# Vision transformer layer with folded patch embedding, attention and GELU feed-forward

A Trainium2 kernel in raw Bass, and a series of changes to it. Each change is traced through the code, then its result is given.

The kernel embeds 128 images in eight groups of 16, normalises the tokens, runs twelve-head attention in two steps of eight images per group, and finishes with an output projection, a second normalisation and a GELU feed-forward. PE does every matrix product and transpose into eight named PSUM banks. ScalarE evacuates transposes, adds biases and computes exponentials and GELU, while VectorE does statistics, softmax, the residual adds and the value bias. GpSimd computes inverse roots and residual biases, and the sync queue loads groups and places the values through DRAM into `vbd`. Each engine walks its own software-pipelined loop over `i`, and counted semaphores such as `pe_t1`, `act_pt` and `dve_val` are what order one engine against another.

## The inputs

The reference program's inputs, by name, type and shape:

~~~text
x: float32 [128, 3, 64, 64]
cls_tok: float32 [1, 1, 192]
L0_tok_proj_weight: float32 [192, 3, 32, 32]
L0_tok_proj_bias: float32 [192]
L0_tok_pinv: float32 [256, 1024]
L0_attn_w_qkv: float32 [192, 576]
L0_attn_b_qkv: float32 [576]
L0_attn_w_out: float32 [192, 192]
L0_attn_b_out: float32 [192]
L0_ffn_in_weight: float32 [768, 192]
L0_ffn_in_bias: float32 [768]
L0_ffn_out_weight: float32 [768, 192]
~~~

## The kernel

This version passes the check below.

~~~python
from contextlib import ExitStack
import concourse.bass as bass
from concourse import mybir
F32 = mybir.dt.float32
F32R = mybir.dt.float32r
ALU = mybir.AluOpType
ACT = mybir.ActivationFunctionType
AX = mybir.AxisListType
P = 128
E = 192
EH = E // 2
HEADS, DK = 12, 16
HH = HEADS // 2
B, C, PIX = 128, 3, 256
OLD = 1024
NP, NT = 16, 17
GB = 16
G = B // GB
GT = GB * NP
TILES = GT // P
CW = 2 * GB
QT = GB * NT
QW = QT + 32 - NT
SB = 8
STEPS = GB // SB
HK = HH * NT
HID = 768
HC = HID // P
XC = C * PIX // P
OC = OLD // P
EPS = 1e-5
SCALE = DK ** -0.5
WARM = 2
def vit_tower(nc, xt, wt, pinvt, pbias, cls, wqkv, bqkv, bv, wout, bout, win, bin_, w2, ident, hmask, v_dram, vcls_dram,
              out_p, out_c):
    with ExitStack() as ctx:
        def sb(name, shape, dt=F32):
            return ctx.enter_context(nc.sbuf_tensor(name, shape, dt))
        def pb(name):
            return ctx.enter_context(nc.psum_tensor(name, [P, 512], F32))
        def sem(name):
            return ctx.enter_context(nc.semaphore(name))
        wt_s = sb("wt_s", [P, OC, C * E])
        pinv_s = sb("pinv_s", [P, OC, PIX])
        wf = sb("wf", [P, 2, C, E])
        wqkv_raw = sb("wqkv_raw", [P, 3, 3 * E])
        wqkv_hi = sb("wqkv_hi", [P, 3, 3 * E], F32R)
        wqkv_lo = sb("wqkv_lo", [P, 2, 3 * E], F32R)
        win_hi = sb("win_hi", [P, 3, HID], F32R)
        win_lo = sb("win_lo", [P, 2, HID], F32R)
        bqkv_s = sb("bqkv_s", [EH, 6])
        wout_s = sb("wout_s", [EH, 2, E])
        bin_s = sb("bin_s", [P, HC])
        w2_s = sb("w2_s", [P, HC, E])
        pbias_s = sb("pbias_s", [P, E])
        bout_s = sb("bout_s", [P, E])
        bv_s = sb("bv_s", [P, E])
        id_s = sb("id_s", [P, P])
        id_r = sb("id_r", [P, P], F32R)
        mask_s = sb("mask_s", [EH, HH])
        mhalf = sb("mhalf", [P, TILES + 1])
        x_s = sb("x_s", [P, 2, XC, GT])
        h_s = sb("h_s", [P, TILES, E])
        hcls = sb("hcls", [P, E])
        hb_s = sb("hb_s", [P, 4, TILES, E])
        hbcls = sb("hbcls", [P, E])
        st = sb("st", [P, 2, TILES + 1, 6])
        mv = sb("mv", [P, 2, TILES + 1, 2])
        ve = sb("ve", [P, 2, TILES + 1])
        rstd = sb("rstd", [P, 2, TILES + 1])
        xn1 = sb("xn1", [P, TILES, E])
        xn2 = sb("xn2", [P, TILES + 1, E])
        xs1 = sb("xs1", [P, TILES, 2, E], F32R)
        xs2 = sb("xs2", [P, TILES + 1, 2, E], F32R)
        xT1 = sb("xT1", [P, 3, GT + CW], F32R)
        xT2 = sb("xT2", [P, 3, GT + P], F32R)
        qT = sb("qT", [EH, 2, 2, QW])
        kT = sb("kT", [EH, 2, QT])
        v_tok = sb("v_tok", [P, TILES, E])
        vcls = sb("vcls", [CW, E])
        kbd = sb("kbd", [EH, 2, 2, GB, HK])
        vbd = sb("vbd", [HK, 2, GB, 2, EH])
        ssub = sb("ssub", [P, 2, HEADS * NT])
        pexp = sb("pexp", [P, 2, HEADS * NT])
        smax = sb("smax", [P, 2 * HEADS])
        ssum = sb("ssum", [P, 2 * HEADS])
        rinv = sb("rinv", [P, 2 * HEADS])
        pT = sb("pT", [HK, 2, 2, 2, P])
        cx = sb("cx", [P, 2, E])
        cT = sb("cT", [EH, 2, 2, GT])
        cTc = sb("cTc", [EH, 2, B])
        h2 = sb("h2", [P, 2, TILES, E])
        h2c = sb("h2c", [P, E])
        win_raw = wt_s[:, 0:4, :].rearrange("p a b -> p (a b)").rearrange("p (c h) -> p c h", c=3)
        gl = wt_s[:, 4:8, :].rearrange("p a b -> p (a b)").rearrange("p (c h) -> p c h", c=HC)
        os_ = sb("os", [P, 2, TILES, E])
        osc = sb("osc", [P, E])
        d_ps = [pb("d0"), pb("d1"), pb("d2"), pb("d3")]
        s_ps, a_ps = pb("s_ps"), pb("a_ps")
        v_ps = [pb("v0"), pb("v1")]
        fold_ps = [s_ps, a_ps, v_ps[0], v_ps[1]]
        def qkv_bank(p, f):
            return d_ps[(2, 3, 0 if p else 1)[f]]
        def half_bank(p, f, m):
            bank = (s_ps, a_ps)[f] if p == 0 and m == 1 else qkv_bank(p, f)
            return bank[:, 0:GT + CW] if p == 0 else bank[:, m * GT:(m + 1) * GT]
        def attn_bank(s):
            return v_ps[0] if s == 1 else a_ps
        def turn_bank(p, t):
            return (v_ps[t] if p >= 2 else d_ps[t + 2 * p])
        def ffn_bank(g, f):
            if g == G - 3 and f == 2:
                return v_ps[1]
            return d_ps[(3, 2 if g == G - 2 else 0, 1)[f]]
        w_in = [sem(f"w_in{k}") for k in range(OC)]
        x_in = [sem("x_in0"), sem("x_in1")]
        cls_in, small_in, wqkv_in, late_in, win_in = map(sem, ("cls_in", "small_in", "wqkv_in", "late_in", "win_in"))
        v_in = [sem("v_in0"), sem("v_in1")]
        v_stored, vcls_stored, vcls_in = map(sem, ("v_stored", "vcls_stored", "vcls_in"))
        out_done = [sem("out_done0"), sem("out_done1"), sem("out_done2")]
        pe_fold, pe_embed, pe_t1, pe_qk, pe_v, pe_s, pe_pt, pe_pv, pe_ct, pe_o, pe_t2, pe_f1, pe_f2 = map(sem, (
            "pe_fold", "pe_embed", "pe_t1", "pe_qk", "pe_v", "pe_s", "pe_pt", "pe_pv", "pe_ct", "pe_o", "pe_t2",
            "pe_f1", "pe_f2"))
        pe_cls_t = sem("pe_cls_t")
        act_x1, act_qk, act_exp, act_pt, act_ct, act_x2, act_g, act_hi1, act_hi2, act_w = map(sem, (
            "act_x1", "act_qk", "act_exp", "act_pt", "act_ct", "act_x2", "act_g", "act_hi1", "act_hi2", "act_w"))
        act_cls_x, act_cls_hi = map(sem, ("act_cls_x", "act_cls_hi"))
        dve_fold, dve_h, dve_xn, dve_lo, dve_k, dve_val, dve_sub, dve_cx, dve_h2, dve_xn2, dve_lo2, dve_out = map(sem, (
            "dve_fold", "dve_h", "dve_xn", "dve_lo", "dve_k", "dve_val", "dve_sub", "dve_cx", "dve_h2", "dve_xn2",
            "dve_lo2", "dve_out"))
        dve_ve, dve_chain, dve_cls_xn, dve_cls_lo, dve_cls_val, dve_init, dve_w = map(sem, (
            "dve_ve", "dve_chain", "dve_cls_xn", "dve_cls_lo", "dve_cls_val", "dve_init", "dve_w"))
        pool_rstd, pool_hb, pool_zero, pool_w = map(sem, ("pool_rstd", "pool_hb", "pool_zero", "pool_w"))
        ITER = range(-2, G + 1)
        order = [("cls", 0)]
        for i in ITER:
            if i >= 1:
                order.append(("ln2", i - 1))
            if i == G - 1:
                order.append(("early", 0))
            if i + 2 < G:
                order.append(("ln1", i + 2))
        nth = {what: n + 1 for n, what in enumerate(order)}
        block = ctx.enter_context(nc.Block())
        @block.sync
        def _(sp):
            def load_x(g):
                if g >= 2:
                    sp.wait_ge(pe_embed, TILES * (g - 1))
                sp.dma_start(x_s[:, g % 2], xt[g]).then_inc(x_in[g % 2], 16)
            for k in range(OC):
                sp.dma_start(wt_s[:, k], wt[:, k]).then_inc(w_in[k], 16)
                if k % 2 == 0:
                    sp.dma_start(pinv_s[:, k:k + 2], pinvt[:, k:k + 2]).then_inc(w_in[k], 16)
            load_x(0)
            load_x(1)
            sp.wait_ge(dve_cls_val, 1)
            sp.dma_start(vcls_dram, vcls[:]).then_inc(vcls_stored, 16)
            sp.wait_ge(pool_zero, 1)
            sp.wait_ge(vcls_stored, 16)
            for h in range(HH):
                sp.dma_start(vbd[h * NT + NP:h * NT + NT, :, :, :, h * DK:(h + 1) * DK].rearrange(
                    "p r b f d -> p (r b f) d"), vcls_dram.rearrange(
                        "i (f d) -> (i f) d", f=2)[:, h * DK:(h + 1) * DK].unsqueeze(0)).then_inc(vcls_in, 16)
            def place_v(g):
                sp.wait_ge(dve_val, g + 1)
                sp.dma_start(v_dram[g].rearrange("(t p) e -> p t e", p=P), v_tok[:]).then_inc(v_stored, 16)
                if g >= 2:
                    sp.wait_ge(pe_pv, STEPS * (g - 1))
                sp.wait_ge(v_stored, 16 * (g + 1))
                for h in range(HH):
                    for hf in range(2):
                        at = hf * EH + h * DK
                        sp.dma_start(vbd[h * NT:h * NT + NP, g % 2, :, hf, h * DK:(h + 1) * DK],
                                     v_dram[g].rearrange("(b t) e -> t b e", t=NP)[:, :, at:at + DK]
                                     ).then_inc(v_in[g % 2], 16)
            sp.wait_ge(pe_fold, 4)
            sp.dma_start(win_raw, win).then_inc(win_in, 16)
            for dst, src in ((wout_s[:], wout), (bin_s[:], bin_), (w2_s[:], w2)):
                sp.dma_start(dst, src).then_inc(late_in, 16)
            load_x(2)
            load_x(3)
            place_v(0)
            for i in range(G + 2):
                if i >= 2:
                    sp.wait_ge(dve_out, TILES * (i - 1))
                    sp.dma_start(out_p[i - 2], os_[:, i % 2]).then_inc(out_done[i % 2], 16)
                if i + 4 < G:
                    load_x(i + 4)
                if i + 1 < G:
                    place_v(i + 1)
            sp.wait_ge(dve_out, TILES * G + 1)
            sp.dma_start(out_c, osc[:]).then_inc(out_done[2], 16)
            sp.wait_ge(out_done[0], 16 * (G // 2))
            sp.wait_ge(out_done[1], 16 * (G // 2))
            sp.wait_ge(out_done[2], 16)
        @block.tensor
        def _(pe):
            def mm(out, lhsT, rhs, start, stop):
                return pe.matmul(out, lhsT, rhs, start=start, stop=stop)
            def split_product(out, hi, lo, cols, xT, n):
                mm(out, hi[:, 0, cols], xT[:, 0, 0:n], True, False)
                mm(out, lo[:, 0, cols], xT[:, 0, 0:n], False, False)
                mm(out, lo[0:E - P, 1, cols], xT[0:E - P, 1, 0:n], False, False)
                mm(out, hi[:, 1, cols], xT[:, 1, 0:n], False, False)
                return mm(out, hi[:, 2, cols], xT[:, 2, 0:n], False, True)
            def fold(k):
                pe.wait_ge(w_in[k], 32 if k % 2 == 0 else 16)
                for ph in range(2):
                    for n in range(2):
                        last = mm(fold_ps[2 * ph + n][:, 0:288], pinv_s[:, k, ph * P:(ph + 1) * P],
                                  wt_s[:, k, n * 288:(n + 1) * 288], k == 0, k == OC - 1)
                        if k == OC - 1:
                            last.then_inc(pe_fold, 1)
            def embed(g, t, bank):
                if t == 0:
                    pe.wait_ge(x_in[g % 2], 16 * (g // 2 + 1))
                for c in range(XC):
                    last = mm(bank[:, 0:E], x_s[:, g % 2, c, t * P:(t + 1) * P], wf[:, c % 2, c // 2, :],
                              c == 0, c == XC - 1)
                last.then_inc(pe_embed, 1)
            def turn(bank, xs, t):
                src = xs[:, t].rearrange("p a e -> p (a e)")
                for c in range(3):
                    last = pe.transpose(bank[:, c * P:(c + 1) * P].bitcast(F32R), src[:, c * P:(c + 1) * P], id_r[:, :])
                return last
            def project_v(bank, t, at):
                cols, tok = slice(2 * E, 3 * E), slice(t * P, (t + 1) * P if t < TILES else GT + CW)
                out = bank[0:tok.stop - tok.start, at:at + E]
                x0, x1, x2 = (xT1[:, c, tok] for c in range(3))
                mm(out, x0, wqkv_hi[:, 0, cols], True, False)
                mm(out, x0, wqkv_lo[:, 0, cols], False, False)
                mm(out, xT1[0:E - P, 1, tok], wqkv_lo[0:E - P, 1, cols], False, False)
                mm(out, x1, wqkv_hi[:, 1, cols], False, False)
                return mm(out, x2, wqkv_hi[:, 2, cols], False, True)
            def project(g, f):
                n = GT + (CW if g == 0 else 0)
                for m in range(2):
                    last = split_product(half_bank(g, f, m)[0:EH, :], wqkv_hi, wqkv_lo,
                                         slice(f * E + m * EH, f * E + (m + 1) * EH), xT1, n)
                return last
            def scores(s):
                g = s // STEPS
                pe.wait_ge(dve_k, g + 1)
                pe.wait_ge(act_qk, 2 * g + 2)
                if s >= 1:
                    pe.wait_ge(dve_sub, s)
                for tl in range(2):
                    for j in range(4):
                        b = (s % STEPS) * SB + tl * 4 + j
                        for hf in range(2):
                            last = mm(s_ps[32 * j:32 * j + 32, tl * 204 + hf * HK:tl * 204 + (hf + 1) * HK],
                                      qT[:, g % 2, hf, b * NT:b * NT + 32], kbd[:, g % 2, hf, b, :], True, True)
                last.then_inc(pe_s, 1)
            def p_transposes(s):
                pe.wait_ge(act_exp, s + 1)
                if s >= 2:
                    pe.wait_ge(act_ct, s)
                for tl in range(2):
                    for hf in range(2):
                        last = pe.transpose(attn_bank(s)[0:HK, (tl * 2 + hf) * P:(tl * 2 + hf + 1) * P],
                                            pexp[:, tl, hf * HK:(hf + 1) * HK], id_s[:, :])
                last.then_inc(pe_pt, 1)
            def pv(s):
                g = s // STEPS
                pe.wait_ge(act_pt, s + 1)
                if s % STEPS == 0:
                    pe.wait_ge(v_in[g % 2], 16 * 2 * HH * (g // 2 + 1))
                if s == 0:
                    pe.wait_ge(vcls_in, 16 * HH)
                for tl in range(2):
                    for hf in range(2):
                        for j in range(4):
                            last = mm(attn_bank(s)[32 * j:32 * j + 32, tl * E + hf * EH:tl * E + (hf + 1) * EH],
                                      pT[:, s % 2, tl, hf, 32 * j:32 * j + 32],
                                      vbd[:, g % 2, (s % STEPS) * SB + tl * 4 + j, hf, :], True, True)
                last.then_inc(pe_pv, 1)
            def c_transposes(s):
                pe.wait_ge(dve_cx, s + 1)
                for tl in range(2):
                    for hf in range(2):
                        last = pe.transpose(attn_bank(s)[0:EH, (hf * 2 + tl) * P:(hf * 2 + tl + 1) * P],
                                            cx[:, tl, hf * EH:(hf + 1) * EH], id_s[:, :])
                last.then_inc(pe_ct, 1)
            def out_proj(bank, lhs, t):
                for kc in range(2):
                    last = mm(bank[:, 0:E], lhs[:, kc, t * P:(t + 1) * P], wout_s[:, kc, :], kc == 0, kc == 1)
                last.then_inc(pe_o, 1)
            def ffn1(bank, f):
                for m in range(2):
                    last = split_product(bank[:, m * GT:(m + 1) * GT], win_hi, win_lo,
                                         slice((2 * f + m) * P, (2 * f + m + 1) * P), xT2, GT)
                last.then_inc(pe_f1, 1)
            def ffn2(bank, t):
                for c in range(HC):
                    last = mm(bank[:, 0:E], gl[:, c, t * P:(t + 1) * P], w2_s[:, c, :], c == 0, c == HC - 1)
                last.then_inc(pe_f2, 1)
            pe.wait_ge(dve_init, 1)
            for n in range(WARM):
                mm(d_ps[3][0:EH, :], cT[:, 0, 0, 0:EH], cT[:, 0].rearrange("p h t -> p (h t)"), True, True)
            for k in range(4):
                fold(k)
            pe.wait_ge(dve_cls_lo, 1)
            turn(d_ps[0], xs1, 0).then_inc(pe_cls_t, 1)
            fold(4)
            fold(5)
            pe.wait_ge(act_cls_x, 1)
            pe.wait_ge(dve_w, 1)
            project_v(d_ps[2], TILES, 0).then_inc(pe_v, 1)
            fold(6)
            fold(7)
            pe.wait_ge(dve_fold, 4)
            def project_group(p, f):
                pe.wait_ge(act_x1, p + 1)
                if f < 2 and p == 0:
                    pe.wait_ge(dve_h, 2 * TILES)
                if f < 2 and p >= 3:
                    pe.wait_ge(dve_out, TILES * (p - 2))
                if f == 2 and p >= 2:
                    pe.wait_ge(dve_h2, TILES * (p - 1))
                if f < 2:
                    project(p, f).then_inc(pe_qk, 1)
                else:
                    for t in range(TILES):
                        last = project_v(qkv_bank(p, f), t, t * E)
                    last.then_inc(pe_v, 1)
            def embed_group(a, t):
                if a >= 3:
                    pe.wait_ge(dve_h2, TILES * (a - 3) + t + 1)
                if a == 0:
                    pe.wait_ge(dve_cls_val, 1)
                if a == 2 and t == 1:
                    pe.wait_ge(dve_val, 1)
                embed(a, t, d_ps[t + (2 if a == 1 else 0)])
            def turn_group(p):
                pe.wait_ge(dve_lo, p + 1)
                if p == 0:
                    pe.wait_ge(dve_h, TILES)
                if p == 1:
                    pe.wait_ge(act_qk, 2)
                if p >= 3:
                    pe.wait_ge(act_x2, p - 2)
                turn(turn_bank(p, 0), xs1, 0)
                turn(turn_bank(p, 1), xs1, 1).then_inc(pe_t1, 1)
            def second_ffn(e, t):
                if t == 0:
                    pe.wait_ge(act_g, 3 * e + 3)
                ffn2(d_ps[2 + t], t)
            for a in range(2):
                for t in range(TILES):
                    embed_group(a, t)
            turn_group(0)
            for f in (2, 1, 0):
                project_group(0, f)
            for i in range(G):
                prj, emb, fin = i + 1 < G, i + 2 < G, i >= 1
                p, a, d = i + 1, i + 2, i - 1
                s0, s1 = STEPS * i, STEPS * i + 1
                if i == 0:
                    embed_group(a, 0)
                    embed_group(a, 1)
                    turn_group(p)
                scores(s0)
                if i == 0:
                    project_group(p, 1)
                    pe.wait_ge(dve_h, TILES * a + 1)
                    project_group(p, 2)
                    p_transposes(s0)
                    scores(s1)
                    project_group(p, 0)
                    pv(s0)
                    p_transposes(s1)
                    pv(s1)
                    continue
                if i == 1:
                    c_transposes(s0 - 2)
                    c_transposes(s0 - 1)
                if prj and i >= 2:
                    turn_group(p)
                if 2 <= i < G - 1:
                    second_ffn(i - 2, 0)
                    second_ffn(i - 2, 1)
                if i == G - 1:
                    ffn1(ffn_bank(i - 2, 2), 2)
                if d == 0:
                    pe.wait_ge(late_in, 16 * 3)
                pe.wait_ge(act_ct, STEPS * (d + 1))
                pe.wait_ge(act_g, 3 * d - (1 if i == G - 1 else 0))
                out_proj(d_ps[0], cT[:, d % 2], 0)
                out_proj(d_ps[1], cT[:, d % 2], 1)
                if i == 1:
                    turn_group(p)
                p_transposes(s0)
                if emb:
                    embed_group(a, 0)
                elif prj:
                    project_group(p, 1)
                pv(s0)
                scores(s1)
                if emb:
                    embed_group(a, 1)
                elif prj:
                    project_group(p, 2)
                else:
                    second_ffn(i - 2, 0)
                if emb:
                    pe.wait_ge(dve_lo2, d + 1)
                    turn(v_ps[0], xs2, 0)
                    turn(v_ps[1], xs2, 1).then_inc(pe_t2, 1)
                c_transposes(s0)
                if not emb:
                    pe.wait_ge(dve_lo2, d + 1)
                    turn(v_ps[0], xs2, 0)
                    turn(v_ps[1], xs2, 1).then_inc(pe_t2, 1)
                if emb:
                    project_group(p, 1)
                    pe.wait_ge(dve_h, TILES * a + 1)
                    project_group(p, 2)
                if i == G - 2:
                    project_group(p, 0)
                if i == G - 1:
                    second_ffn(i - 2, 1)
                p_transposes(s1)
                if emb:
                    project_group(p, 0)
                if i == G - 1:
                    pe.wait_ge(act_ct, s0 + 1)
                    out_proj(d_ps[0], cT[:, i % 2], 0)
                if i != G - 2:
                    pv(s1)
                pe.wait_ge(act_x2, d + 1)
                if d == 0:
                    pe.wait_ge(pool_w, 1)
                if prj:
                    pe.wait_ge(act_qk, 2 * p + 1)
                else:
                    pe.wait_ge(dve_out, TILES * d)
                ffn1(d_ps[3], 0)
                if i == G - 2:
                    pv(s1)
                if prj:
                    pe.wait_ge(dve_val, p + 1)
                ffn1(ffn_bank(d, 1), 1)
                c_transposes(s1)
                if emb:
                    pe.wait_ge(dve_h, TILES * a + 2)
                if i != G - 2:
                    ffn1(ffn_bank(d, 2), 2)
                if i == G - 1:
                    pe.wait_ge(dve_lo2, G)
                    turn(d_ps[0], xs2, 2).then_inc(pe_t2, 1)
            def early_ffn(bank, chunks):
                for n, c in enumerate(chunks):
                    last = split_product(bank[:, n * P:(n + 1) * P], win_hi, win_lo, slice(c * P, (c + 1) * P),
                                         xT2[:, :, GT:GT + P], P)
                last.then_inc(pe_f1, 1)
            pe.wait_ge(act_ct, STEPS * G)
            out_proj(s_ps, cT[:, (G - 1) % 2], 1)
            out_proj(a_ps, cTc, 0)
            second_ffn(G - 2, 0)
            pe.wait_ge(act_x2, G)
            early_ffn(v_ps[0], range(4))
            early_ffn(v_ps[1], range(4, HC))
            pe.wait_ge(dve_lo2, G + 1)
            turn(d_ps[0], xs2, 0)
            turn(s_ps, xs2, 1).then_inc(pe_t2, 1)
            second_ffn(G - 2, 1)
            pe.wait_ge(act_g, 3 * (G - 1) + 2)
            ffn2(d_ps[1], 2)
            pe.wait_ge(act_x2, G + 1)
            pe.wait_ge(dve_out, TILES * (G - 1))
            for f in range(3):
                ffn1((d_ps[2], d_ps[3], a_ps)[f], f)
            for f in range(3):
                pe.wait_ge(act_g, 3 * (G - 1) + 2 + f + 1)
                for c in (2 * f, 2 * f + 1):
                    for t in range(2):
                        last = mm(v_ps[t][:, 0:E], gl[:, c, t * P:(t + 1) * P], w2_s[:, c, :], c == 0, c == HC - 1)
                        if c == HC - 1:
                            last.then_inc(pe_f2, 1)
        @block.scalar
        def _(act):
            act.dma_start(hcls[:], cls.partition_broadcast(P)).then_inc(cls_in, 16)
            act.dma_start(wqkv_raw[:], wqkv).then_inc(wqkv_in, 16)
            for dst, src in ((id_s[:], ident), (mask_s[:], hmask), (bqkv_s[:], bqkv),
                             (pbias_s[:], pbias.partition_broadcast(P)), (bout_s[:], bout.partition_broadcast(P)),
                             (bv_s[:], bv.partition_broadcast(P))):
                act.dma_start(dst, src).then_inc(small_in, 16)
            def exp(s):
                act.wait_ge(dve_sub, s + 1)
                if s >= 1:
                    act.wait_ge(pe_pt, s)
                act.activation(pexp[:], ssub[:], ACT.Exp, scale=SCALE).then_inc(act_exp, 1)
            def p_out(s):
                act.wait_ge(pe_pt, s + 1)
                act.activation(pT[:, s % 2].rearrange("p a b q -> p (a b q)"), attn_bank(s)[0:HK, :], ACT.Copy).then_inc(act_pt, 1)
            def c_out(s):
                g = s // STEPS
                act.wait_ge(pe_ct, s + 1)
                if s % STEPS == 0 and g >= 2:
                    act.wait_ge(pe_o, TILES * (g - 1))
                src = attn_bank(s)[0:EH, :].rearrange("p (h b q) -> p h b q", h=2, q=32)
                dst = cT[:, g % 2, :, (s % STEPS) * P:(s % STEPS + 1) * P].rearrange("p h (b q) -> p h b q", q=NP)
                act.activation(dst, src[:, :, :, 0:NP], ACT.Copy)
                act.activation(cTc[:, :, s * SB:(s + 1) * SB], src[:, :, :, NP], ACT.Copy).then_inc(act_ct, 1)
            def with_bias(f, m, src, dst):
                return act.activation(dst, src, ACT.Identity, bias=bqkv_s[:, 2 * f + m:2 * f + m + 1])
            def images(f, r, m):
                return (qT[:, r, m, 0:QT], kT[:, m, :])[f].rearrange("p (b t) -> p b t", t=NT)
            def qk_out(g, f):
                act.wait_ge(pe_qk, 2 * g + (1 if f == 1 else 2))
                if f == 0 and g >= 2:
                    act.wait_ge(pe_s, STEPS * (g - 1))
                if f == 1 and g >= 1:
                    act.wait_ge(dve_k, g)
                for m in range(2):
                    bank = half_bank(g, f, m)[0:EH, :]
                    last = with_bias(f, m, bank[:, 0:GT].rearrange("p (b t) -> p b t", t=NP),
                                     images(f, g % 2, m)[:, :, 0:NP])
                    if g == 0:
                        for r in range(2 if f == 0 else 1):
                            last = with_bias(f, m, bank[:, GT:GT + GB], images(f, r, m)[:, :, NP])
                last.then_inc(act_qk, 1)
            def turn_out(bank, xT, t):
                return act.activation(xT[:, :, t * P:(t + 1) * P],
                                      bank[:, 0:3 * P].rearrange("p (c t) -> p c t", c=3), ACT.Copy)
            def high(xs, xn, n, at=0):
                return act.activation(xs[:, at:at + n, 0, :], xn[:, at:at + n, :], ACT.Copy)
            def gelu(g, f):
                act.wait_ge(pe_f1, 3 * g + f + 1)
                if f == 0 and g >= 1:
                    act.wait_ge(pe_f2, TILES * g)
                for m in range(2):
                    last = act.activation(gl[:, 2 * f + m, 0:GT], ffn_bank(g, f)[:, m * GT:(m + 1) * GT],
                                          ACT.Gelu, bias=bin_s[:, 2 * f + m:2 * f + m + 1])
                last.then_inc(act_g, 1)
            act.wait_ge(small_in, 16 * 6)
            act.activation(id_r[:], id_s[:], ACT.Copy)
            act.wait_ge(dve_cls_xn, 1)
            high(xs1, xn1, 1).then_inc(act_cls_hi, 1)
            act.wait_ge(wqkv_in, 16)
            act.activation(wqkv_hi[:], wqkv_raw[:], ACT.Copy).then_inc(act_w, 1)
            act.wait_ge(pe_cls_t, 1)
            act.activation(xT1[:, :, GT:GT + CW], d_ps[0][:, 0:3 * P].rearrange("p (c t) -> p c t", c=3)[:, :, 0:CW],
                           ACT.Copy).then_inc(act_cls_x, 1)
            act.wait_ge(dve_init, 2)
            def turned_1(p):
                act.wait_ge(pe_t1, p + 1)
                if p >= 1:
                    act.wait_ge(pe_qk, 2 * p)
                    act.wait_ge(pe_v, p + 1)
                for t in range(TILES):
                    last = turn_out(turn_bank(p, t), xT1, t)
                last.then_inc(act_x1, 1)
            def high_1(a):
                act.wait_ge(dve_xn, a + 1)
                if a >= 1:
                    act.wait_ge(pe_t1, a)
                high(xs1, xn1, TILES).then_inc(act_hi1, 1)
            high_1(0)
            turned_1(0)
            high_1(1)
            qk_out(0, 1)
            qk_out(0, 0)
            for i in range(G):
                prj, emb, fin = i + 1 < G, i + 2 < G, i >= 1
                p, a, d = i + 1, i + 2, i - 1
                s0, s1 = STEPS * i, STEPS * i + 1
                if i >= 2 and prj:
                    turned_1(p)
                if i == 0:
                    turned_1(p)
                exp(s0)
                if i == 1:
                    turned_1(p)
                if i == 0:
                    qk_out(p, 1)
                    p_out(s0)
                    exp(s1)
                    high_1(a)
                    qk_out(p, 0)
                    p_out(s1)
                    c_out(s0)
                    c_out(s1)
                    continue
                p_out(s0)
                if i == G - 1:
                    gelu(i - 2, 2)
                if i == 1:
                    act.wait_ge(win_in, 16)
                    act.activation(win_hi[:], win_raw, ACT.Copy).then_inc(act_w, 1)
                act.wait_ge(dve_xn2, d + 1)
                if d >= 1:
                    act.wait_ge(pe_t2, d)
                high(xs2, xn2, TILES).then_inc(act_hi2, 1)
                if i == G - 2:
                    qk_out(p, 1)
                exp(s1)
                if not emb:
                    c_out(s0)
                act.wait_ge(pe_t2, d + 1)
                if d >= 1:
                    act.wait_ge(pe_f1, 3 * d)
                turn_out(v_ps[0], xT2, 0)
                turn_out(v_ps[1], xT2, 1).then_inc(act_x2, 1)
                if emb:
                    c_out(s0)
                    qk_out(p, 1)
                if i == G - 2:
                    qk_out(p, 0)
                p_out(s1)
                if emb:
                    high_1(a)
                    qk_out(p, 0)
                if d == 0:
                    act.wait_ge(late_in, 16 * 3)
                gelu(d, 0)
                if i == G - 1:
                    act.wait_ge(dve_xn2, G)
                    high(xs2, xn2, 1, at=2).then_inc(act_hi2, 1)
                gelu(d, 1)
                c_out(s1)
                if i != G - 2:
                    gelu(d, 2)
            act.wait_ge(pe_t2, G)
            turn_out(d_ps[0], xT2, 2).then_inc(act_x2, 1)
            act.wait_ge(dve_xn2, G + 1)
            act.wait_ge(pe_t2, G - 1)
            high(xs2, xn2, 2).then_inc(act_hi2, 1)
            for bank, part in ((v_ps[0], range(4)), (v_ps[1], range(4, HC))):
                act.wait_ge(pe_f1, 3 * (G - 1) + (1 if part[0] == 0 else 2))
                for n, c in enumerate(part):
                    last = act.activation(gl[:, c, GT:GT + P], bank[:, n * P:(n + 1) * P], ACT.Gelu,
                                          bias=bin_s[:, c:c + 1])
                last.then_inc(act_g, 1)
            act.wait_ge(pe_t2, G + 1)
            act.wait_ge(pe_f1, 3 * (G - 1))
            turn_out(d_ps[0], xT2, 0)
            turn_out(s_ps, xT2, 1).then_inc(act_x2, 1)
            act.wait_ge(pe_f2, TILES * (G - 1))
            for f in range(3):
                act.wait_ge(pe_f1, 3 * (G - 1) + 2 + f + 1)
                for m in range(2):
                    last = act.activation(gl[:, 2 * f + m, 0:GT], (d_ps[2], d_ps[3], a_ps)[f][:, m * GT:(m + 1) * GT],
                                          ACT.Gelu, bias=bin_s[:, 2 * f + m:2 * f + m + 1])
                last.then_inc(act_g, 1)
        @block.vector
        def _(dve):
            linked = [0]
            def link(ins):
                linked[0] += 1
                ins.then_inc(dve_chain, 1)
                dve.wait_ge(dve_chain, linked[0])
            def stats(src, ln, n, at=0):
                for t in range(at, at + n):
                    link(dve.bn_stats(st[:, ln, t, :], src(t)))
                for t in range(at, at + n):
                    ins = dve.bn_aggr(mv[:, ln, t, :], st[:, ln, t, :])
                link(ins)
                dve.tensor_scalar(ve[:, ln, at:at + n], mv[:, ln, at:at + n, 1], EPS, None,
                                  ALU.add).then_inc(dve_ve, 1)
            def normalise(src, dst, ln, n, what, at=0):
                dve.wait_ge(pool_rstd, nth[what])
                for t in range(at, at + n):
                    ins = dve.tensor_scalar(dst[:, t, :], src(t), mv[:, ln, t, 0:1], rstd[:, ln, t:t + 1],
                                            ALU.subtract, ALU.mult)
                return ins
            def low(xs, xn, n, at=0):
                return dve.tensor_tensor(xs[:, at:at + n, 1, :], xn[:, at:at + n, :],
                                         xs[:, at:at + n, 0, :].bitcast(F32), ALU.subtract)
            def softmax_top(s):
                dve.wait_ge(pe_s, s + 1)
                sc = s_ps[:, 0:2 * HEADS * NT].rearrange("p (h k) -> p h k", k=NT)
                link(dve.tensor_reduce(smax[:], sc, AX.X, ALU.max))
                if s >= 1:
                    dve.wait_ge(act_exp, s)
                dve.tensor_tensor(ssub[:].rearrange("p a (h k) -> p (a h) k", k=NT), sc,
                                  smax[:].unsqueeze(2).to_broadcast([P, 2 * HEADS, NT]),
                                  ALU.subtract).then_inc(dve_sub, 1)
            def softmax_sum(s):
                dve.wait_ge(act_exp, s + 1)
                link(dve.tensor_reduce(ssum[:], pexp[:].rearrange("p a (h k) -> p (a h) k", k=NT), AX.X, ALU.add))
                dve.reciprocal(rinv[:], ssum[:]).then_inc(dve_chain, 1)
                linked[0] += 1
                return linked[0]
            def context(s, summed):
                dve.wait_ge(pe_pv, s + 1)
                dve.wait_ge(dve_chain, summed)
                if s >= 1:
                    dve.wait_ge(pe_ct, s)
                dve.tensor_tensor(cx[:].rearrange("p a (h d) -> p (a h) d", d=DK),
                                  attn_bank(s)[:, 0:2 * E].rearrange("p (h d) -> p h d", d=DK),
                                  rinv[:].unsqueeze(2).to_broadcast([P, 2 * HEADS, DK]),
                                  ALU.mult).then_inc(dve_cx, 1)
            def masks(g):
                dve.wait_ge(act_qk, 2 * g + 1)
                if g >= 2:
                    dve.wait_ge(pe_s, STEPS * (g - 1))
                for h in range(HH):
                    ins = dve.tensor_scalar(
                        kbd[:, g % 2, :, :, h * NT:(h + 1) * NT].rearrange("p a b t -> p (a b) t"),
                        kT[:].rearrange("p a (b t) -> p (a b) t", t=NT), mask_s[:, h:h + 1], None, ALU.mult)
                ins.then_inc(dve_k, 1)
            def values(g):
                dve.wait_ge(pe_v, g + 2)
                if g >= 1:
                    dve.wait_ge(v_stored, 16 * g)
                dve.tensor_tensor(v_tok[:], qkv_bank(g, 2)[:, 0:TILES * E].rearrange("p (t e) -> p t e", e=E),
                                  bv_s[:].unsqueeze(1).to_broadcast([P, TILES, E]), ALU.add).then_inc(dve_val, 1)
            dve.memset(cT[:, 0].rearrange("p h t -> p (h t)"), 0.0).then_inc(dve_init, 1)
            dve.memset(mhalf[:], -0.5)
            for r in range(2):
                for m in range(2):
                    ins = dve.memset(qT[:, r, m, QT:QW], 0.0)
            ins.then_inc(dve_init, 1)
            dve.wait_ge(cls_in, 16)
            stats(lambda t: hcls[:], 0, 1)
            normalise(lambda t: hcls[:], xn1, 0, 1, ("cls", 0)).then_inc(dve_cls_xn, 1)
            dve.wait_ge(act_cls_hi, 1)
            low(xs1, xn1, 1).then_inc(dve_cls_lo, 1)
            dve.wait_ge(act_w, 1)
            dve.tensor_tensor(wqkv_lo[:], wqkv_raw[:, 0:2], wqkv_hi[:, 0:2].bitcast(F32),
                              ALU.subtract).then_inc(dve_w, 1)
            dve.wait_ge(small_in, 16 * 6)
            dve.wait_ge(pe_v, 1)
            dve.tensor_tensor(vcls[:], d_ps[2][0:CW, 0:E], bv_s[0:CW, :], ALU.add).then_inc(dve_cls_val, 1)
            for n in range(4):
                dve.wait_ge(pe_fold, n + 1)
                dve.tensor_copy(wf[:, n // 2].rearrange("p c e -> p (c e)")[:, (n % 2) * 288:(n % 2 + 1) * 288],
                                fold_ps[n][:, 0:288]).then_inc(dve_fold, 1)
            def embedded(a, t):
                dve.wait_ge(pe_embed, TILES * a + t + 1)
                if a >= 1 and t == 0:
                    dve.wait_ge(pool_hb, a)
                dve.tensor_tensor(h_s[:, t, :], d_ps[t + (2 if a == 1 else 0)][:, 0:E], pbias_s[:],
                                  ALU.add).then_inc(dve_h, 1)
            def norm_stats_1(a):
                dve.wait_ge(dve_h, TILES * (a + 1))
                stats(lambda t: h_s[:, t, :], 0, TILES)
            def norm_1(a):
                if a >= 1:
                    dve.wait_ge(act_hi1, a)
                normalise(lambda t: h_s[:, t, :], xn1, 0, TILES, ("ln1", a)).then_inc(dve_xn, 1)
            def low_1(a):
                dve.wait_ge(dve_xn, a + 1)
                dve.wait_ge(act_hi1, a + 1)
                low(xs1, xn1, TILES).then_inc(dve_lo, 1)
            def finished(e, t):
                if e >= 2 and t == 0:
                    dve.wait_ge(out_done[e % 2], 16 * (e // 2))
                dve.wait_ge(pe_f2, TILES * e + t + 1)
                dve.tensor_tensor(os_[:, e % 2, t, :], d_ps[2 + t][:, 0:E], h2[:, e % 2, t, :],
                                  ALU.add).then_inc(dve_out, 1)
            for t in range(TILES):
                embedded(0, t)
            norm_stats_1(0)
            norm_1(0)
            low_1(0)
            for t in range(TILES):
                embedded(1, t)
            norm_stats_1(1)
            norm_1(1)
            values(0)
            masks(0)
            low_1(1)
            for i in range(G):
                prj, emb, fin = i + 1 < G, i + 2 < G, i >= 1
                p, a, d = i + 1, i + 2, i - 1
                s0, s1 = STEPS * i, STEPS * i + 1
                if i == 0:
                    embedded(a, 0)
                    embedded(a, 1)
                    norm_stats_1(a)
                    softmax_top(s0)
                    norm_1(a)
                    values(p)
                    summed = softmax_sum(s0)
                    softmax_top(s1)
                    masks(p)
                    context(s0, summed)
                    summed = softmax_sum(s1)
                    low_1(a)
                    context(s1, summed)
                    continue
                softmax_top(s0)
                if 2 <= i < G - 1:
                    finished(i - 2, 0)
                if i >= 2:
                    summed = softmax_sum(s0)
                if 2 <= i < G - 1:
                    finished(i - 2, 1)
                dve.wait_ge(pool_hb, d + 1)
                for t in range(TILES):
                    dve.wait_ge(pe_o, TILES * d + t + 1)
                    dve.tensor_tensor(h2[:, d % 2, t, :], d_ps[t][:, 0:E], hb_s[:, d % 4, t, :],
                                      ALU.add).then_inc(dve_h2, 1)
                dve.wait_ge(dve_h2, TILES * (d + 1))
                stats(lambda t: h2[:, d % 2, t, :], 1, TILES)
                if i == 1:
                    summed = softmax_sum(s0)
                if d >= 1:
                    dve.wait_ge(act_hi2, d)
                normalise(lambda t: h2[:, d % 2, t, :], xn2, 1, TILES, ("ln2", d)).then_inc(dve_xn2, 1)
                dve.wait_ge(dve_xn2, d + 1)
                if emb:
                    embedded(a, 0)
                context(s0, summed)
                if not emb:
                    softmax_top(s1)
                dve.wait_ge(act_hi2, d + 1)
                low(xs2, xn2, TILES).then_inc(dve_lo2, 1)
                if emb:
                    softmax_top(s1)
                if emb:
                    embedded(a, 1)
                    norm_stats_1(a)
                if i == G - 2:
                    values(p)
                if i == G - 1:
                    finished(i - 2, 0)
                summed = softmax_sum(s1)
                if emb:
                    norm_1(a)
                if prj:
                    masks(p)
                if i == G - 1:
                    finished(i - 2, 1)
                    dve.wait_ge(pe_o, TILES * i + 1)
                    dve.wait_ge(pool_hb, i + 1)
                    link(dve.tensor_tensor(h2[:, i % 2, 0, :], d_ps[0][:, 0:E], hb_s[:, i % 4, 0, :], ALU.add))
                    stats(lambda t: h2[:, i % 2, 0, :], 1, 1, at=2)
                if emb:
                    values(p)
                context(s1, summed)
                if i == G - 1:
                    normalise(lambda t: h2[:, i % 2, 0, :], xn2, 1, 1, ("early", 0), at=2).then_inc(dve_xn2, 1)
                    dve.wait_ge(dve_xn2, G)
                    dve.wait_ge(act_hi2, G)
                    low(xs2, xn2, 1, at=2).then_inc(dve_lo2, 1)
                if emb:
                    low_1(a)
            d = G - 1
            last_h2 = [h2[:, d % 2, 1, :], h2c[:]]
            for t in range(2):
                dve.wait_ge(pe_o, TILES * d + t + 2)
                ins = dve.tensor_tensor(last_h2[t], (s_ps, a_ps)[t][:, 0:E], (hb_s[:, d % 4, 1, :], hbcls[:])[t],
                                        ALU.add)
            link(ins)
            stats(lambda t: last_h2[t], 1, 2)
            dve.wait_ge(act_hi2, G - 1)
            normalise(lambda t: last_h2[t], xn2, 1, 2, ("ln2", d)).then_inc(dve_xn2, 1)
            finished(G - 2, 0)
            dve.wait_ge(dve_xn2, G + 1)
            dve.wait_ge(act_hi2, G + 1)
            low(xs2, xn2, 2).then_inc(dve_lo2, 1)
            finished(G - 2, 1)
            dve.wait_ge(out_done[d % 2], 16 * (d // 2))
            dve.wait_ge(pe_f2, TILES * d + 1)
            dve.tensor_tensor(os_[:, d % 2, 0, :], d_ps[1][:, 0:E], h2[:, d % 2, 0, :], ALU.add).then_inc(dve_out, 1)
            for t in range(2):
                dve.wait_ge(pe_f2, TILES * d + t + 2)
                dve.tensor_tensor((os_[:, d % 2, 1, :], osc[:])[t], v_ps[t][:, 0:E], last_h2[t],
                                  ALU.add).then_inc(dve_out, 1)
        @block.gpsimd
        def _(pool):
            def inverse_root(ln, n, what, at=0):
                pool.wait_ge(dve_ve, nth[what])
                pool.tensor_tensor(rstd[:, ln, at:at + n], ve[:, ln, at:at + n], mhalf[:, 0:n],
                                   ALU.pow).then_inc(pool_rstd, 1)
            pool.wait_ge(dve_init, 2)
            inverse_root(0, 1, ("cls", 0))
            pool.memset(vbd[:].rearrange("p r b f e -> p (r b f e)"), 0.0).then_inc(pool_zero, 1)
            pool.wait_ge(small_in, 16 * 6)
            pool.wait_ge(cls_in, 16)
            pool.tensor_tensor(hbcls[:], hcls[:], bout_s[:], ALU.add)
            for i in ITER:
                a, d = i + 2, i - 1
                if d >= 0:
                    inverse_root(1, TILES, ("ln2", d))
                if d == 0:
                    pool.wait_ge(act_w, 2)
                    pool.tensor_tensor(win_lo[:], win_raw[:, 0:2], win_hi[:, 0:2].bitcast(F32),
                                       ALU.subtract).then_inc(pool_w, 1)
                if i == G - 1:
                    inverse_root(1, 1, ("early", 0), at=2)
                if a < G:
                    inverse_root(0, TILES, ("ln1", a))
                    pool.tensor_tensor(hb_s[:, a % 4], h_s[:], bout_s[:].unsqueeze(1).to_broadcast([P, TILES, E]),
                                       ALU.add).then_inc(pool_hb, 1)
def kernel(x, cls_tok, L0_tok_proj_weight, L0_tok_proj_bias, L0_tok_pinv, L0_attn_w_qkv, L0_attn_b_qkv,
           L0_attn_w_out, L0_attn_b_out, L0_ffn_in_weight, L0_ffn_in_bias, L0_ffn_out_weight):
    import numpy as np
    import concourse.bacc as bacc
    from concourse.bass_utils import run_bass_kernel_spmd
    def lay(a):
        return np.ascontiguousarray(a)
    def chunks(w):
        return np.concatenate([w, w], axis=0).reshape(3, P, -1).transpose(1, 0, 2)
    xp = np.asarray(x).reshape(G, GB, C, 4, 16, 4, 16).transpose(0, 2, 4, 6, 1, 3, 5)
    xp = xp.reshape(G, XC, P, GT).transpose(0, 2, 1, 3)
    wt = np.asarray(L0_tok_proj_weight).reshape(E, C, OC, P).transpose(3, 2, 1, 0).reshape(P, OC, C * E)
    pinvt = np.asarray(L0_tok_pinv).reshape(PIX, OC, P).transpose(2, 1, 0)
    arrays = {
        "xt": lay(xp), "wt": lay(wt), "pinvt": lay(pinvt),
        "pbias": lay(L0_tok_proj_bias), "cls": lay(np.asarray(cls_tok).reshape(E)),
        "wqkv": lay(chunks(np.asarray(L0_attn_w_qkv))),
        "bqkv": lay(np.asarray(L0_attn_b_qkv).reshape(6, EH).T),
        "bv": lay(np.asarray(L0_attn_b_qkv)[2 * E:]),
        "wout": lay(np.asarray(L0_attn_w_out).reshape(2, EH, E).transpose(1, 0, 2)),
        "bout": lay(L0_attn_b_out),
        "win": lay(chunks(np.asarray(L0_ffn_in_weight).T)),
        "bin_": lay(np.asarray(L0_ffn_in_bias).reshape(HC, P).T),
        "w2": lay(np.asarray(L0_ffn_out_weight).reshape(HC, P, E).transpose(1, 0, 2)),
        "ident": np.eye(P, dtype=np.float32),
        "hmask": np.repeat(np.eye(HH, dtype=np.float32), DK, axis=0),
    }
    nc = bacc.Bacc("TRN2", target_bir_lowering=False, num_devices=1)
    args = [nc.dram_tensor(n, a.shape, F32, kind="ExternalInput").ap() for n, a in arrays.items()]
    v_dram = nc.dram_tensor("v_dram", [G, GT, E], F32, kind="Internal").ap()
    vcls_dram = nc.dram_tensor("vcls_dram", [CW, E], F32, kind="Internal").ap()
    out_p = nc.dram_tensor("out_p", [G, P, TILES, E], F32, kind="ExternalOutput").ap()
    out_c = nc.dram_tensor("out_c", [B, E], F32, kind="ExternalOutput").ap()
    vit_tower(nc, *args, v_dram, vcls_dram, out_p, out_c)
    r = run_bass_kernel_spmd(nc, [arrays], core_ids=[0]).results[0]
    patches = np.asarray(r["out_p"]).transpose(0, 2, 1, 3).reshape(B, NP, E)
    return np.concatenate([np.asarray(r["out_c"]).reshape(B, 1, E), patches], axis=1)
~~~

## The check

Each version is built for the chip and then run in the instruction-level simulator with its race detector on. The run must end, and the outputs must be finite and agree with the reference within bounds. A version can fail by a data race (a PSUM bank conflict among them), a semaphore race, a deadlock, NaN or inf, wrong values, a read of memory that it has not written, or a refusal by the build. The simulator fills memory that was never written with NaN and refuses most reads of bytes that still belong to an earlier tile.

## Change 1, to the kernel above

~~~diff
--- before.py
+++ after.py
@@ -325,8 +325,8 @@
                         last = project_v(qkv_bank(p, f), t, t * E)
                     last.then_inc(pe_v, 1)
             def embed_group(a, t):
-                if a >= 3:
-                    pe.wait_ge(dve_h2, TILES * (a - 3) + t + 1)
+                if t == 0 and a >= 3:
+                    pe.wait_ge(dve_h2, TILES * (a - 2))
                 if a == 0:
                     pe.wait_ge(dve_cls_val, 1)
                 if a == 2 and t == 1:
@@ -370,10 +370,10 @@
                     project_group(p, 0)
                     pv(s0)
                     p_transposes(s1)
+                    c_transposes(s0)
                     pv(s1)
                     continue
                 if i == 1:
-                    c_transposes(s0 - 2)
                     c_transposes(s0 - 1)
                 if prj and i >= 2:
                     turn_group(p)
@@ -388,8 +388,6 @@
                 pe.wait_ge(act_g, 3 * d - (1 if i == G - 1 else 0))
                 out_proj(d_ps[0], cT[:, d % 2], 0)
                 out_proj(d_ps[1], cT[:, d % 2], 1)
-                if i == 1:
-                    turn_group(p)
                 p_transposes(s0)
                 if emb:
                     embed_group(a, 0)
@@ -416,18 +414,14 @@
                     project_group(p, 1)
                     pe.wait_ge(dve_h, TILES * a + 1)
                     project_group(p, 2)
-                if i == G - 2:
+                p_transposes(s1)
+                if prj:
                     project_group(p, 0)
-                if i == G - 1:
+                else:
                     second_ffn(i - 2, 1)
-                p_transposes(s1)
-                if emb:
-                    project_group(p, 0)
-                if i == G - 1:
                     pe.wait_ge(act_ct, s0 + 1)
                     out_proj(d_ps[0], cT[:, i % 2], 0)
-                if i != G - 2:
-                    pv(s1)
+                pv(s1)
                 pe.wait_ge(act_x2, d + 1)
                 if d == 0:
                     pe.wait_ge(pool_w, 1)
@@ -436,13 +430,13 @@
                 else:
                     pe.wait_ge(dve_out, TILES * d)
                 ffn1(d_ps[3], 0)
-                if i == G - 2:
-                    pv(s1)
                 if prj:
                     pe.wait_ge(dve_val, p + 1)
-                ffn1(ffn_bank(d, 1), 1)
+                if not emb:
+                    ffn1(ffn_bank(d, 1), 1)
                 c_transposes(s1)
                 if emb:
+                    ffn1(ffn_bank(d, 1), 1)
                     pe.wait_ge(dve_h, TILES * a + 2)
                 if i != G - 2:
                     ffn1(ffn_bank(d, 2), 2)
@@ -568,12 +562,11 @@
                 s0, s1 = STEPS * i, STEPS * i + 1
                 if i >= 2 and prj:
                     turned_1(p)
-                if i == 0:
-                    turned_1(p)
                 exp(s0)
                 if i == 1:
                     turned_1(p)
                 if i == 0:
+                    turned_1(p)
                     qk_out(p, 1)
                     p_out(s0)
                     exp(s1)
@@ -606,20 +599,22 @@
                 if emb:
                     c_out(s0)
                     qk_out(p, 1)
-                if i == G - 2:
-                    qk_out(p, 0)
                 p_out(s1)
                 if emb:
                     high_1(a)
+                if prj:
                     qk_out(p, 0)
                 if d == 0:
                     act.wait_ge(late_in, 16 * 3)
                 gelu(d, 0)
+                if not emb:
+                    gelu(d, 1)
+                c_out(s1)
+                if emb:
+                    gelu(d, 1)
                 if i == G - 1:
                     act.wait_ge(dve_xn2, G)
                     high(xs2, xn2, 1, at=2).then_inc(act_hi2, 1)
-                gelu(d, 1)
-                c_out(s1)
                 if i != G - 2:
                     gelu(d, 2)
             act.wait_ge(pe_t2, G)
@@ -770,13 +765,13 @@
                 if i == 0:
                     embedded(a, 0)
                     embedded(a, 1)
+                    softmax_top(s0)
                     norm_stats_1(a)
-                    softmax_top(s0)
                     norm_1(a)
-                    values(p)
                     summed = softmax_sum(s0)
                     softmax_top(s1)
                     masks(p)
+                    values(p)
                     context(s0, summed)
                     summed = softmax_sum(s1)
                     low_1(a)
@@ -805,12 +800,9 @@
                 if emb:
                     embedded(a, 0)
                 context(s0, summed)
-                if not emb:
-                    softmax_top(s1)
                 dve.wait_ge(act_hi2, d + 1)
                 low(xs2, xn2, TILES).then_inc(dve_lo2, 1)
-                if emb:
-                    softmax_top(s1)
+                softmax_top(s1)
                 if emb:
                     embedded(a, 1)
                     norm_stats_1(a)
@@ -829,8 +821,6 @@
                     dve.wait_ge(pool_hb, i + 1)
                     link(dve.tensor_tensor(h2[:, i % 2, 0, :], d_ps[0][:, 0:E], hb_s[:, i % 4, 0, :], ALU.add))
                     stats(lambda t: h2[:, i % 2, 0, :], 1, 1, at=2)
-                if emb:
-                    values(p)
                 context(s1, summed)
                 if i == G - 1:
                     normalise(lambda t: h2[:, i % 2, 0, :], xn2, 1, 1, ("early", 0), at=2).then_inc(dve_xn2, 1)
@@ -838,6 +828,7 @@
                     dve.wait_ge(act_hi2, G)
                     low(xs2, xn2, 1, at=2).then_inc(dve_lo2, 1)
                 if emb:
+                    values(p)
                     low_1(a)
             d = G - 1
             last_h2 = [h2[:, d % 2, 1, :], h2c[:]]
~~~

The change reorders PE, ScalarE and VectorE work across loop iterations, drops the `turn_group(p)` call at `i == 1`, and has `embed_group` wait once for both `dve_h2` tiles. Two things are to be checked: whether every `pe_t1` count that `turned_1` waits for is supplied by a `turn_group` call, and whether `values(p)`, now behind `context(s1)`, can raise `dve_val` before PE's wait needs it.

`turned_1(p)` opens with `act.wait_ge(pe_t1, p + 1)`, and each `turn_group` call adds one to `pe_t1`. PE calls `turn_group(0)` before the loop and `turn_group(p)` with p = 1 at i == 0, which makes 2. The remaining call stands under `if prj and i >= 2:`, so none has p = 2. ScalarE still runs `turned_1(p)` at i == 1 and waits for 3.

The third increment can come only from PE's trip i == 2. At i == 1 PE passes `p_transposes(s0)`, because `exp(s0)` precedes `turned_1(p)`, and then meets `pv(s0)` with s0 = 2, where `pe.wait_ge(act_pt, s + 1)` needs 3. That count comes from `p_out(s0)`, which ScalarE issues behind `turned_1(p)`. ScalarE waits for PE and PE waits for ScalarE.

For `values(p)`, `context(s1)` needs `pv(s1)` and `c_transposes(s0)`, and PE issues both ahead of `pe.wait_ge(dve_val, p + 1)`. This place closes no circle of its own. VectorE stops earlier, in `context(s0)`, which needs the third `pe_pv`.

Verdict: it deadlocks.

Result: the version deadlocked.

~~~text
DeadlockException: Deadlock detected!
simulate(): machine quiescent with 17 timeline(s) still parked — deadlock:
  core 0 I-118: parked on SemWait { wait: SyncWait { sync_type: semaphore, id: 124, ant_name: Some("pe_embed"), wait_mode: sem_ge_imm, wait_value: Some(8), wait_reg: None }, receive_overhead_ns: 0 }
  core 0 I-2108: parked on SemWait { wait: SyncWait { sync_type: semaphore, id: 125, ant_name: Some("pe_t1"), wait_mode: sem_ge_imm, wait_value: Some(3), wait_reg: None }, receive_overhead_ns: 4 }
  core 0 I-2629: parked on SemWait { wait: SyncWait { sync_type: semaphore, id: 130, ant_name: Some("pe_pv"), wait_mode: sem_ge_imm, wait_value: Some(3), wait_reg: None }, receive_overhead_ns: 11 }
[cut]
~~~

## Change 2, to the kernel above

~~~diff
--- before.py
+++ after.py
@@ -325,8 +325,8 @@
                         last = project_v(qkv_bank(p, f), t, t * E)
                     last.then_inc(pe_v, 1)
             def embed_group(a, t):
-                if a >= 3:
-                    pe.wait_ge(dve_h2, TILES * (a - 3) + t + 1)
+                if t == 0 and a >= 3:
+                    pe.wait_ge(dve_h2, TILES * (a - 2))
                 if a == 0:
                     pe.wait_ge(dve_cls_val, 1)
                 if a == 2 and t == 1:
@@ -370,10 +370,10 @@
                     project_group(p, 0)
                     pv(s0)
                     p_transposes(s1)
+                    c_transposes(s0)
                     pv(s1)
                     continue
                 if i == 1:
-                    c_transposes(s0 - 2)
                     c_transposes(s0 - 1)
                 if prj and i >= 2:
                     turn_group(p)
@@ -416,18 +416,14 @@
                     project_group(p, 1)
                     pe.wait_ge(dve_h, TILES * a + 1)
                     project_group(p, 2)
-                if i == G - 2:
+                p_transposes(s1)
+                if prj:
                     project_group(p, 0)
-                if i == G - 1:
+                else:
                     second_ffn(i - 2, 1)
-                p_transposes(s1)
-                if emb:
-                    project_group(p, 0)
-                if i == G - 1:
                     pe.wait_ge(act_ct, s0 + 1)
                     out_proj(d_ps[0], cT[:, i % 2], 0)
-                if i != G - 2:
-                    pv(s1)
+                pv(s1)
                 pe.wait_ge(act_x2, d + 1)
                 if d == 0:
                     pe.wait_ge(pool_w, 1)
@@ -436,13 +432,13 @@
                 else:
                     pe.wait_ge(dve_out, TILES * d)
                 ffn1(d_ps[3], 0)
-                if i == G - 2:
-                    pv(s1)
                 if prj:
                     pe.wait_ge(dve_val, p + 1)
-                ffn1(ffn_bank(d, 1), 1)
+                if not emb:
+                    ffn1(ffn_bank(d, 1), 1)
                 c_transposes(s1)
                 if emb:
+                    ffn1(ffn_bank(d, 1), 1)
                     pe.wait_ge(dve_h, TILES * a + 2)
                 if i != G - 2:
                     ffn1(ffn_bank(d, 2), 2)
@@ -568,12 +564,11 @@
                 s0, s1 = STEPS * i, STEPS * i + 1
                 if i >= 2 and prj:
                     turned_1(p)
-                if i == 0:
-                    turned_1(p)
                 exp(s0)
                 if i == 1:
                     turned_1(p)
                 if i == 0:
+                    turned_1(p)
                     qk_out(p, 1)
                     p_out(s0)
                     exp(s1)
@@ -606,20 +601,22 @@
                 if emb:
                     c_out(s0)
                     qk_out(p, 1)
-                if i == G - 2:
-                    qk_out(p, 0)
                 p_out(s1)
                 if emb:
                     high_1(a)
+                if prj:
                     qk_out(p, 0)
                 if d == 0:
                     act.wait_ge(late_in, 16 * 3)
                 gelu(d, 0)
+                if not emb:
+                    gelu(d, 1)
+                c_out(s1)
+                if emb:
+                    gelu(d, 1)
                 if i == G - 1:
                     act.wait_ge(dve_xn2, G)
                     high(xs2, xn2, 1, at=2).then_inc(act_hi2, 1)
-                gelu(d, 1)
-                c_out(s1)
                 if i != G - 2:
                     gelu(d, 2)
             act.wait_ge(pe_t2, G)
@@ -770,13 +767,13 @@
                 if i == 0:
                     embedded(a, 0)
                     embedded(a, 1)
+                    softmax_top(s0)
                     norm_stats_1(a)
-                    softmax_top(s0)
                     norm_1(a)
-                    values(p)
                     summed = softmax_sum(s0)
                     softmax_top(s1)
                     masks(p)
+                    values(p)
                     context(s0, summed)
                     summed = softmax_sum(s1)
                     low_1(a)
@@ -805,12 +802,9 @@
                 if emb:
                     embedded(a, 0)
                 context(s0, summed)
-                if not emb:
-                    softmax_top(s1)
                 dve.wait_ge(act_hi2, d + 1)
                 low(xs2, xn2, TILES).then_inc(dve_lo2, 1)
-                if emb:
-                    softmax_top(s1)
+                softmax_top(s1)
                 if emb:
                     embedded(a, 1)
                     norm_stats_1(a)
@@ -829,8 +823,6 @@
                     dve.wait_ge(pool_hb, i + 1)
                     link(dve.tensor_tensor(h2[:, i % 2, 0, :], d_ps[0][:, 0:E], hb_s[:, i % 4, 0, :], ALU.add))
                     stats(lambda t: h2[:, i % 2, 0, :], 1, 1, at=2)
-                if emb:
-                    values(p)
                 context(s1, summed)
                 if i == G - 1:
                     normalise(lambda t: h2[:, i % 2, 0, :], xn2, 1, 1, ("early", 0), at=2).then_inc(dve_xn2, 1)
@@ -838,6 +830,7 @@
                     dve.wait_ge(act_hi2, G)
                     low(xs2, xn2, 1, at=2).then_inc(dve_lo2, 1)
                 if emb:
+                    values(p)
                     low_1(a)
             d = G - 1
             last_h2 = [h2[:, d % 2, 1, :], h2c[:]]
~~~

The change reorders attention, projection and feed-forward work on PE, ScalarE and VectorE, and has `embed_group` wait once for both `dve_h2` tiles. Two things are to be checked: whether `values(p)`, now behind `context(s1)`, can raise `dve_val` with only what PE issues before its wait, and whether `c_transposes(s0)` at `i == 0` overwrites `a_ps` only after `context(s0)` has read it.

For i from 1 to 5 PE issues `c_transposes(s0)`, `project_group(p, 2)`, `p_transposes(s1)` and `pv(s1)` ahead of `pe.wait_ge(dve_val, p + 1)`. `context(s1)` needs `pe_pv` at s1 + 1 and `pe_ct` at s1, which `pv(s1)` and `c_transposes(s0)` supply. `values(p)` then needs `pe_v` at p + 2, one from the class token and one per group up to p, and 16 * p of `v_stored` from groups already released by an earlier `dve_val`. The calls for groups 0 to p make p + 1 counts, so the wait is fed without anything behind it.

`attn_bank(s)` returns `v_ps[0]` only for s == 1, so step 0 uses `a_ps`. `pv(s0)` writes it, `context(s0)` reads it and raises `dve_cx` to 1, and `c_transposes(s0)` waits for exactly that 1. `p_transposes(s1)` in between writes `v_ps[0]`. On the way to `context(s0)` VectorE needs `pe_s` 2, `act_qk` 3, `pe_v` 3 and `pe_pv` 1, all fed by PE work already issued. The read precedes the overwrite.

Verdict: it passes the check.

Result: the version passed the check.

## Change 3, to the kernel above

~~~diff
--- before.py
+++ after.py
@@ -370,10 +370,10 @@
                     project_group(p, 0)
                     pv(s0)
                     p_transposes(s1)
+                    c_transposes(s0)
                     pv(s1)
                     continue
                 if i == 1:
-                    c_transposes(s0 - 2)
                     c_transposes(s0 - 1)
                 if prj and i >= 2:
                     turn_group(p)
~~~

The change moves PE's `c_transposes` of step 0 from iteration 1 into iteration 0, between `p_transposes(s1)` and `pv(s1)`. Two things are to be checked: whether `context(s0)` can raise `dve_cx` without anything PE issues from `pv(s1)` on, and whether `a_ps` is overwritten by these transposes only after `context(s0)` has read the `pv(s0)` result.

Beside `pe_embed` 6, `pool_hb` 2, `pool_rstd` 4 and `act_hi1` 2, which are raised without `pv(s1)`, VectorE's path to `context(s0)` at i == 0 has these needs from other engines: `pe_s` 1 and 2 for the two `softmax_top` calls, `pe_v` 3 and `v_stored` 16 for `values(p)`, `act_exp` 1, `act_qk` 3 for `masks(p)`, and `pe_pv` 1. PE issues both `scores`, `project_group(p, 1)`, `project_group(p, 2)` and `pv(s0)` ahead of the moved transposes. `qk_out(p, 1)` gives the third `act_qk` right after `exp(s0)`, and `place_v(0)` stores after `values(0)`. With s == 0 `context` skips its `pe_ct` wait, so `dve_cx` reaches 1 with nothing from `pv(s1)` on.

`attn_bank(s)` is `v_ps[0]` for s == 1 and `a_ps` otherwise. `pv(s0)` writes `a_ps`, `context(s0)` reads it and carries `.then_inc(dve_cx, 1)`, and `c_transposes(s0)` opens with `pe.wait_ge(dve_cx, s + 1)`, here 1. The intervening `p_transposes(s1)` writes `v_ps[0]`. After the transposes `c_out(s0)` reads `a_ps`, and its next writer, `p_transposes` of step 2, waits for `act_ct` 2. Each use of the bank follows the one before it.

Verdict: it passes the check.

Result: the version passed the check.

## Change 4, on top of change 3

~~~diff
--- before.py
+++ after.py
@@ -325,8 +325,8 @@
                         last = project_v(qkv_bank(p, f), t, t * E)
                     last.then_inc(pe_v, 1)
             def embed_group(a, t):
-                if a >= 3:
-                    pe.wait_ge(dve_h2, TILES * (a - 3) + t + 1)
+                if t == 0 and a >= 3:
+                    pe.wait_ge(dve_h2, TILES * (a - 2))
                 if a == 0:
                     pe.wait_ge(dve_cls_val, 1)
                 if a == 2 and t == 1:
@@ -568,12 +568,11 @@
                 s0, s1 = STEPS * i, STEPS * i + 1
                 if i >= 2 and prj:
                     turned_1(p)
-                if i == 0:
-                    turned_1(p)
                 exp(s0)
                 if i == 1:
                     turned_1(p)
                 if i == 0:
+                    turned_1(p)
                     qk_out(p, 1)
                     p_out(s0)
                     exp(s1)
@@ -606,20 +605,22 @@
                 if emb:
                     c_out(s0)
                     qk_out(p, 1)
-                if i == G - 2:
-                    qk_out(p, 0)
                 p_out(s1)
                 if emb:
                     high_1(a)
+                if prj:
                     qk_out(p, 0)
                 if d == 0:
                     act.wait_ge(late_in, 16 * 3)
                 gelu(d, 0)
+                if not emb:
+                    gelu(d, 1)
+                c_out(s1)
+                if emb:
+                    gelu(d, 1)
                 if i == G - 1:
                     act.wait_ge(dve_xn2, G)
                     high(xs2, xn2, 1, at=2).then_inc(act_hi2, 1)
-                gelu(d, 1)
-                c_out(s1)
                 if i != G - 2:
                     gelu(d, 2)
             act.wait_ge(pe_t2, G)
@@ -770,13 +771,13 @@
                 if i == 0:
                     embedded(a, 0)
                     embedded(a, 1)
+                    softmax_top(s0)
                     norm_stats_1(a)
-                    softmax_top(s0)
                     norm_1(a)
-                    values(p)
                     summed = softmax_sum(s0)
                     softmax_top(s1)
                     masks(p)
+                    values(p)
                     context(s0, summed)
                     summed = softmax_sum(s1)
                     low_1(a)
@@ -805,12 +806,9 @@
                 if emb:
                     embedded(a, 0)
                 context(s0, summed)
-                if not emb:
-                    softmax_top(s1)
                 dve.wait_ge(act_hi2, d + 1)
                 low(xs2, xn2, TILES).then_inc(dve_lo2, 1)
-                if emb:
-                    softmax_top(s1)
+                softmax_top(s1)
                 if emb:
                     embedded(a, 1)
                     norm_stats_1(a)
@@ -829,8 +827,6 @@
                     dve.wait_ge(pool_hb, i + 1)
                     link(dve.tensor_tensor(h2[:, i % 2, 0, :], d_ps[0][:, 0:E], hb_s[:, i % 4, 0, :], ALU.add))
                     stats(lambda t: h2[:, i % 2, 0, :], 1, 1, at=2)
-                if emb:
-                    values(p)
                 context(s1, summed)
                 if i == G - 1:
                     normalise(lambda t: h2[:, i % 2, 0, :], xn2, 1, 1, ("early", 0), at=2).then_inc(dve_xn2, 1)
@@ -838,6 +834,7 @@
                     dve.wait_ge(act_hi2, G)
                     low(xs2, xn2, 1, at=2).then_inc(dve_lo2, 1)
                 if emb:
+                    values(p)
                     low_1(a)
             d = G - 1
             last_h2 = [h2[:, d % 2, 1, :], h2c[:]]
~~~

The change reorders ScalarE and VectorE work, leaving PE's order unchanged, and has `embed_group` wait once for both `dve_h2` tiles. Two things are to be checked: whether `c_out(s1)`, now ahead of `gelu(d, 1)` when `emb` holds, can get its `pe_ct` count from PE's order, and whether `values(p)`, now after `context(s1)`, can raise `dve_val` before PE's wait needs it.

With `emb` true and i >= 1 PE issues `ffn1(d_ps[3], 0)`, `pe.wait_ge(dve_val, p + 1)`, `ffn1(ffn_bank(d, 1), 1)` and then `c_transposes(s1)`, which is number s1 + 1 on `pe_ct`, the count `c_out(s1)` waits for. Between the first `ffn1` and these transposes PE waits for `dve_val` and `dve_cx` only, never for `act_g`. Its earlier `act_x2`, `act_qk` and `act_pt` waits are fed by `turn_out`, `qk_out(p, 1)` and `p_out(s1)`, which ScalarE issues ahead of `gelu(d, 0)`. So `c_out(s1)` is served without `gelu(d, 1)`.

`context(s1)` needs `pe_pv` at s1 + 1 and `pe_ct` at s1. PE issues `c_transposes(s0)` and, under `if i != G - 2:`, `pv(s1)` ahead of the `dve_val` wait. `values(p)` then needs `pe_v` at p + 2, from `project_group(p, 2)`, also issued ahead, and 16 * p of `v_stored` from earlier groups. Its source `d_ps[0]` is next written by `ffn1(ffn_bank(d, 1), 1)`, behind that wait. At i == G - 2 `values(p)` stays ahead of `softmax_sum(s1)`.

Verdict: it passes the check.

Result: the version passed the check.

## Change 5, on top of change 4

~~~diff
--- before.py
+++ after.py
@@ -386,14 +386,16 @@
                     pe.wait_ge(late_in, 16 * 3)
                 pe.wait_ge(act_ct, STEPS * (d + 1))
                 pe.wait_ge(act_g, 3 * d - (1 if i == G - 1 else 0))
+                if i == 1:
+                    pe.wait_ge(dve_h, TILES * a + 1)
                 out_proj(d_ps[0], cT[:, d % 2], 0)
                 out_proj(d_ps[1], cT[:, d % 2], 1)
                 if i == 1:
                     turn_group(p)
                 p_transposes(s0)
-                if emb:
+                if emb and i >= 2:
                     embed_group(a, 0)
-                elif prj:
+                elif i == G - 2:
                     project_group(p, 1)
                 pv(s0)
                 scores(s1)
~~~

The change adds a `dve_h` wait before `out_proj` at `i == 1`, limits the in-loop `embed_group(a, 0)` to `i >= 2`, and rewrites the `project_group(p, 1)` condition. Two things are to be checked: whether work issued before the new wait brings `dve_h` to `TILES * a + 1`, and whether every `embedded(a, t)` on VectorE still has a matching `embed_group(a, t)` on PE.

At i == 1, a is 3, so `pe.wait_ge(dve_h, TILES * a + 1)` asks for 7. `dve_h` rises once per `embedded(a, t)`, and the calls for a = 0, 1 and 2 give 6. The seventh is `embedded(a, 0)` of VectorE's own trip i == 1, where it stands behind the `h2` adds of d = 0. The first of those waits with `dve.wait_ge(pe_o, TILES * d + t + 1)` for `pe_o` 1.

`pe_o` is raised only by `out_proj`, and its first call on PE stands directly behind the new wait. PE needs the seventh `dve_h` from VectorE, and VectorE needs the first `pe_o` from PE. ScalarE then stops in `turned_1(p)`, since `turn_group(p)` also lies behind PE's wait, and nothing else can move.

The second place is a fault too. `if emb and i >= 2:` skips `embed_group(a, 0)` at i == 1, while VectorE keeps `embedded(a, 0)` for a = 3, so tile 0 of that group has no PE call. PE stops ahead of that line, so the circle is met first.

Verdict: it deadlocks.

Result: the version deadlocked.

~~~text
DeadlockException: Deadlock detected!
simulate(): machine quiescent with 56 timeline(s) still parked — deadlock:
  core 0 I-118: parked on SemWait { wait: SyncWait { sync_type: semaphore, id: 124, ant_name: Some("pe_embed"), wait_mode: sem_ge_imm, wait_value: Some(8), wait_reg: None }, receive_overhead_ns: 0 }
  core 0 I-2108: parked on SemWait { wait: SyncWait { sync_type: semaphore, id: 125, ant_name: Some("pe_t1"), wait_mode: sem_ge_imm, wait_value: Some(3), wait_reg: None }, receive_overhead_ns: 4 }
  core 0 I-2604: parked on SemWait { wait: SyncWait { sync_type: semaphore, id: 132, ant_name: Some("pe_o"), wait_mode: sem_ge_imm, wait_value: Some(1), wait_reg: None }, receive_overhead_ns: 7 }
[cut]
~~~
